# A change to a kernel

A Trainium2 kernel in raw Bass. Each change is traced through the code before it is run; then its result is given, and at the end why.

## The inputs

From the reference program:

~~~python
kernel_name = 'mk_seq_preln_d1_jaxref_r4_3fe075'
~~~

The reference program's inputs, by name, type and shape:

~~~text
L0_attn_inputs: float32 [16, 512, 256]
L0_attn_W_qkv: float32 [256, 4096]
L0_attn_W_out: float32 [2048, 256]
L0_ffn_U1: float32 [256, 64]
L0_ffn_V1: float32 [64, 1024]
L0_ffn_b1: float32 [1024]
L0_ffn_U2: float32 [1024, 64]
L0_ffn_V2: float32 [64, 256]
L0_ffn_b2: float32 [256]
~~~

## The kernel

This version passes the check below. Parts that the changes do not touch are left out, as marked.

~~~python
from contextlib import ExitStack
import concourse.bass as bass
from concourse import mybir
F32 = mybir.dt.float32
F16 = mybir.dt.float16
BF16 = mybir.dt.bfloat16
ALU = mybir.AluOpType
ACT = mybir.ActivationFunctionType
P = 128
D = 256
DC = D // P
S = 512
T = S // P
HD = 64
KV = 16
QD = 2 * KV * HD
KD = KV * HD
FF = 1024
FC = FF // P
RANK = 64
RING = 8
SEG = 5
AUG = 10
AUG0, MAX0 = 64, 96
ATT = 7
EPS = 1e-5
W_SCALE, WO_SCALE, FFN_SCALE = 16.0, 32.0, 8.0
Q_OUT = 1.0 / (W_SCALE * 8.0)
KV_OUT = 1.0 / W_SCALE
SCORE_BLOCKS = [[(0, 0, 0, 512)], [(1, 0, 0, 512)],
                [(0, 1, 0, 384), (0, 3, 384, 128)], [(1, 1, 0, 384), (1, 3, 384, 128)],
                [(0, 2, 0, 256), (1, 2, 256, 256)]]
P_AT = {(h, kt): (n, off) for n, blocks in enumerate(SCORE_BLOCKS) for h, kt, off, _ in blocks}
MAX_BLOCKS = [[(0, 3, 0)], [(0, 2, 0), (0, 0, 384)], [(0, 1, 0), (1, 1, 256)],
              [(1, 3, 0)], [(1, 2, 0), (1, 0, 384)]]
K_DMAS, Q_DMAS = 6, 4
MAX_SEG, K_SEG, V_SEG, O_SEG = 2, 0, 4, 4
OUT_RING, OUT_GROUP, OUT_LAG, OUT_SEG = 8, 4, 12, 4
X_LOAD = 1
# ... lines 40 to 44 left out
LN2_AT = {(9 + t, 2): t for t in range(T)}
LN2_T_AT = {(9 + t, 3): t for t in range(T)}
U1_AT = {(9 + t, 4): t for t in range(T)}
H_PAIRS = {(13, 1): 0, (15, 1): 1, (1, 1): 2, (3, 1): 3}
SPLIT_PAIRS = {(13, 2): 0, (15, 2): 1, (1, 2): 2, (3, 2): 3}
U2_PAIRS = {(14, 3): 0, (0, 3): 1, (2, 3): 2, (4, 3): 3}
QF_AT, Y_AT, STORE_AT = (5, 0), (5, 3), 5
X_PAIRS = {(15, 3): 0, (15, 4): 1}
def before(s, n, lag):
    return divmod(SEG * s + n - lag, SEG)
def q_segment(s):
    return 2 if s % 2 else 1
def q_lag(s):
    return 1
def k_lag(s):
    return 1
def v_lag(s):
    return 1 if s >= 8 else 0
SKIP_BANK = (6, 7)
# ... lines 64 to 92 left out
BANKS = 3
PROJ = {use: k % BANKS for k, use in enumerate(projection_order())}
MULTIPLES = (1, 2, 4, 8, 16, 32, 64, 80, 128, 192)
FREE = 1
FIRST, MID, LAST, TAIL = "first", "mid", "last", "tail"
def steps(mode):
    return range(STORE_AT + 1) if mode == TAIL else range(KV)
class Count:
    def __init__(self, i, regs=None, times=1, plus=0):
        self.i, self.regs, self.times, self.plus = i, regs, times, plus
    def __add__(self, n):
        return Count(self.i, self.regs, self.times, self.plus + n)
    __radd__ = __add__
    def __sub__(self, n):
        return self + -n
    def __mul__(self, n):
        return Count(self.i, self.regs, self.times * n, self.plus * n)
    __rmul__ = __mul__
    def __gt__(self, n):
        return bool(self.regs) or self.value() > n
    def value(self):
        return self.i * self.times + self.plus
def out_use(s):
    return (s - OUT_LAG) % KV // OUT_GROUP, (s - OUT_LAG) % KV % OUT_GROUP
def out_before(i, s):
    kv = s - ATT - 1
    return 16 * i + (kv - OUT_RING) // OUT_GROUP * OUT_GROUP + OUT_GROUP
def out_in(mode, s):
    return mode in (FIRST, MID) if s >= OUT_LAG else mode in (MID, LAST)
def in_stage(mode, s, lag):
    return s >= lag if mode == FIRST else s < lag if mode == LAST else mode == MID
def layer(nc, x, w_qkv, w_out, u1, v1, b1, u2, v2, b2, k_aug, q_aug, ident_d, ident_b_d, causal_d, out):
    B = x.shape[0]
    ctx = ExitStack()
    with ctx:
        def sb(name, shape, dt):
            return ctx.enter_context(nc.sbuf_tensor(name, shape, dt))
        def psum(name):
            return ctx.enter_context(nc.psum_tensor(name, [P, 512], F32))
        def sem(name):
            return ctx.enter_context(nc.semaphore(name))
        wqkv = [sb(f"wqkv_{p}", [P, DC, QD + 2 * KD], F16) for p in ("hi", "lo")]
        wo = [sb(f"wo_{p}", [P, KV, D], F16) for p in ("hi", "lo")]
# ... lines 136 to 159 left out
        ot = sb("o_t", [P, OUT_RING, 2, S], F16)
# ... lines 161 to 166 left out
        bst = sb("bn_stats", [P, T, 6], F32)
        agg = sb("bn_aggr", [P, T, 2], F32)
# ... lines 169 to 171 left out
        xacc = sb("x_acc", [P, T, D], F32)
        x2 = sb("x2_rows", [P, T, D], F32)
        bst2 = sb("bn_stats2", [P, T, 6], F32)
        agg2 = sb("bn_aggr2", [P, T, 2], F32)
        veps2 = sb("var_eps2", [P, T], F32)
# ... lines 177 to 179 left out
        h_f = sb("h_f32", [P, 2, S], F32)
        q_sum = sb("ffn_q_sum", [P, S], F32)
# ... lines 182 to 185 left out
        score_bank = [psum("scores0"), psum("scores1")]
        max_bank = [psum("max_scores0"), psum("max_scores1")]
        o_bank = psum("o_acc")
        proj_bank = [psum(f"proj{b}") for b in range(BANKS)]
# ... lines 190 to 192 left out
        xres_in, y_out = [sem(f"xres_in{t}") for t in range(T)], sem("y_out")
# ... lines 194 to 197 left out
        ot_in = [sem("ot_in0"), sem("ot_in1")]
        pe_scores, pe_max, pe_av, pe_m = sem("pe_scores"), sem("pe_max"), sem("pe_av"), sem("pe_m")
        pe_ln1, pe_ln2, pe_q, pe_k, pe_v = sem("pe_ln1"), sem("pe_ln2"), sem("pe_q"), sem("pe_k"), sem("pe_v")
        pe_op, pe_pp, pe_h, pe_u2, pe_y = sem("pe_op"), sem("pe_pp"), sem("pe_h"), sem("pe_u2"), sem("pe_y")
        hi_q, hi_k, hi_v, hi_o, hi_m = sem("hi_q"), sem("hi_k"), sem("hi_v"), sem("hi_o"), sem("hi_m")
        hi_ln1, hi_ln2, hi_pp, hi_qf = sem("hi_ln1"), sem("hi_ln2"), sem("hi_pp"), sem("hi_qf")
        exp_done, hi_p, lo_p = sem("exp_done"), sem("hi_p"), sem("lo_p")
        gelu_done, hi_h, lo_h = sem("gelu_done"), sem("hi_h"), sem("lo_h")
        u_acc = sem("ffn_q_sum_done")
        max_done, lo_q, lo_k, lo_v, lo_o, lo_m = sem("max_done"), sem("lo_q"), sem("lo_k"), sem("lo_v"), sem("lo_o"), sem("lo_m")
# ... lines 208 to 211 left out
        acc_done, st2, ag2, ve2, rs2, x2n_done = sem("acc_done"), sem("ln2_stats"), sem("ln2_aggr"), sem("ln2_veps"), sem("ln2_rstd"), sem("ln2_done")
        gate = sem("gate")
        block = ctx.enter_context(nc.Block())
        def at(count):
            if not isinstance(count, Count):
                return count
            if not count.regs:
                return count.value()
            if not count.plus:
                return count.regs[count.times]
            count.regs["eng"].reg_add(count.regs["target"], count.regs[count.times], count.plus)
            return count.regs["target"]
        def max_place(s, n):
            return max_bank[(SEG * s + n) % 2], 2
        def iterations(name, eng, body):
            body(Count(0), FIRST)
            for i in range(1, B):
                body(Count(i), MID)
            body(Count(B), LAST)
            body(Count(B + 1), TAIL)
        def ffn_batch(i, s):
            return i - 1 if s >= 8 else i - 2
        def ffn_in(i, s):
            return 0 <= ffn_batch(i, s).value() < B
        def x_src(b):
            return x[b].rearrange("(t p) d -> p t d", p=P)
        @block.sync
        def _(sp):
            sp.sem_inc(y_out, FREE)
            stage = [qa, qb]
            sp.dma_start(xt[:, :, :], x_src(0)).then_inc(x_in, 16)
# ... lines 243 to 324 left out
        def _(pe):
# ... lines 326 to 329 left out
            def mm(out_ap, lhs, rhs, start, stop):
                return nc.tensor.matmul(out_ap, lhs, rhs, start=start, stop=stop, skip_group_check=True)
            def split_mm(out_ap, lhs, rhs, first=True, last=True):
                mm(out_ap, lhs[1], rhs[0], first, False)
                mm(out_ap, lhs[0], rhs[1], False, False)
                return mm(out_ap, lhs[0], rhs[0], False, last)
            pe.wait_ge(ident_in, 16)
            def transpose_x(b, pair):
                bank = proj_bank[PROJ["x", pair]]
                if pair == 0:
                    pe.wait_ge(xn_done, at(T * (b + 1)))
                for c in range(DC):
                    for t in range(2):
                        col = (c * 2 + t) * P
                        last = nc.tensor.transpose(bank[:, col:col + P], xt[:, 2 * pair + t, c * P:(c + 1) * P], ident[:, :])
                last.then_inc(pe_ln1, 1)
# ... lines 346 to 349 left out
            def body(i, mode):
                def next_proj(use, semaphore, count):
                    b = PROJ[use]
                    if b in proj_free:
                        read, times = proj_free[b]
                        pe.wait_ge(read, at(times))
                    proj_free[b] = (semaphore, count)
                    return proj_bank[b]
                def scores(s, n):
                    a = i * KV + s - ATT
                    r = (s - ATT) % RING
                    if n == 0:
                        if (s - ATT) % 4 == 0:
                            q4 = (s - ATT) // 4
                            pe.wait_ge(m_in[q4 % 2], at(32 * (2 * i + q4 // 2 + 1)))
                    if SEG * a + n - 1 > 0:
                        pe.wait_ge(exp_done, at(SEG * a + n - 1))
                    bank = score_bank[(SEG * s + n) % 2]
                    for h, kt, off, width in SCORE_BLOCKS[n]:
                        keys = slice(kt * P, (kt + 1) * P)
                        o = bank[:, off:off + width]
                        mm(o, ka[:, r, keys], qa[:, r, h, kt * P:S], True, False)
                        mm(o[:, 0:P], causal[:, S - P:S], ident_b[:, :], False, False)
                        last = mm(o, kb[:, r, keys], qb[:, r, h, kt * P:S], False, True)
                    last.then_inc(pe_scores, 1)
# ... lines 375 to 391 left out
                def transpose_max(s):
                    gr = i * 4 + (s - 6) // 4
                    bank = next_proj(("max", s), lo_m, gr + 1)
                    pe.wait_ge(max_done, at(4 * SEG * (gr + 1)))
                    nc.tensor.transpose(bank[0:8 * T, 0:P], mcol[:, (s - 6) // 4 % 2, :, :].rearrange("p c t -> p (c t)"),
                                        ident[:, :]).then_inc(pe_m, 1)
# ... lines 398 to 416 left out
                def project(bank, col, semaphore):
                    for c in range(DC):
                        last = split_mm(bank[:, :], [w[:, c, col:col + P] for w in wqkv],
                                        [v[:, c, :] for v in xnt], c == 0, c == DC - 1)
                    last.then_inc(semaphore, 1)
                def project_v(s):
                    t, half = s % 8, s // 8
                    bank = next_proj(("v", s), lo_v, i * 8 + half * 4 + t + 1)
                    col = QD + KD + half * 512
                    for c in range(DC):
                        last = split_mm(bank[:, :], [v[:, c, t * P:(t + 1) * P] for v in xnt],
                                        [w[:, c, col:col + 512] for w in wqkv], c == 0, c == DC - 1)
                    last.then_inc(pe_v, 1)
                def project_out(s):
                    group, t = out_use(s)
                    bank = next_proj(("out", s), acc_done, 16 * i + s - OUT_LAG + 1)
                    if t == 0:
                        for slot in range(2):
                            pe.wait_ge(ot_in[slot], at(16 * (8 * i + (s - OUT_LAG) // 2 + 2)))
                    for k in range(OUT_GROUP):
                        kv = OUT_GROUP * group + k
                        last = split_mm(bank[:, 0:D], [ot[:, kv % OUT_RING, part, t * P:(t + 1) * P] for part in range(2)],
                                        [w[:, kv, :] for w in wo], k == 0, k == OUT_GROUP - 1)
                    last.then_inc(pe_op, 1)
                def transpose_x2(t):
                    u = (i - 1) * 4 + t
                    bank = next_proj(("ln2", t), lo_ln2, u + 1)
                    pe.wait_ge(x2n_done, at(u + 1))
                    for c in range(DC):
                        last = nc.tensor.transpose(bank[:, c * P:(c + 1) * P], x2n[:, c * P:(c + 1) * P], ident[:, :])
                    last.then_inc(pe_ln2, 1)
                def ffn_p(t):
                    u = (i - 1) * 4 + t
                    bank = next_proj(("p", t), lo_pp, u + 1)
                    pe.wait_ge(lo_ln2, at(u + 1))
                    for c in range(DC):
                        last = split_mm(bank[0:RANK, 0:P], [w[:, c, :] for w in u1s],
                                        [v[:, c, :] for v in x2nt], c == 0, c == DC - 1)
                    last.then_inc(pe_pp, 1)
                def ffn_h(f, pair):
                    for c in (2 * pair, 2 * pair + 1):
                        bank = next_proj(("h", c), gelu_done, f * FC + c + 1)
                        if c == 0:
                            pe.wait_ge(lo_pp, at(4 * (f + 1)))
                        mm(bank[:, :], v1s[1][:, c * P:(c + 1) * P], pp[:, :], True, False)
                        mm(bank[:, :], v1s[0][:, c * P:(c + 1) * P], pp[:, :], False, True).then_inc(pe_h, 1)
                def ffn_u2(f, pair):
                    bank = next_proj(("u", pair), u_acc, f * 4 + pair + 1)
                    for c in (2 * pair, 2 * pair + 1):
                        pe.wait_ge(hi_h, at(f * FC + c + 1))
                        mm(bank[:, :], u2s[:, c, :], h_hi[:, c % 2, :], c % 2 == 0, False)
                        pe.wait_ge(lo_h, at(f * FC + c + 1 + FREE))
                        mm(bank[:, :], u2s[:, c, :], h_lo[:, c % 2, :], False, c % 2 == 1).then_inc(pe_u2, 1)
                def ffn_y(f, pair):
                    bank = next_proj(("y", pair), y_done, 2 * f + pair + 1 + FREE)
                    if pair == 0:
                        pe.wait_ge(lo_qf, at(f + 1 + FREE))
                    for t in range(2):
                        tok = slice((2 * pair + t) * P, (2 * pair + t + 1) * P)
                        last = split_mm(bank[:, t * D:(t + 1) * D], [qf_hi[:, tok], qf_lo[:, tok]],
                                        [v[:, :] for v in v2s])
                    last.then_inc(pe_y, 1)
                for s in steps(mode):
                    if mode == FIRST and s == 2:
# ... lines 481 to 483 left out
                        pe.wait_ge(const_in, 64)
                    if mode == FIRST and s == 8:
                        pe.wait_ge(set_done, 1)
                    for n in range(SEG):
                        if in_stage(mode, s, ATT):
                            scores(s, n)
                        if (s, n) in H_PAIRS and ffn_in(i, s):
                            ffn_h(ffn_batch(i, s), H_PAIRS[s, n])
                        if n == MAX_SEG and s % 4 == 2 and in_stage(mode, s, 6):
                            transpose_max(s)
                        if in_stage(mode, s, 2):
                            max_scores(s, n)
                        if (s, n) in X_PAIRS and mode in (FIRST, MID):
                            pair = X_PAIRS[s, n]
                            next_proj(("x", pair), lo_ln1, 2 * (i + 1) + pair + 1)
                            transpose_x(i + 1, pair)
                        if n == K_SEG and s % 2 == 1 and mode in (FIRST, MID):
                            pair = (s - 1) // 2
                            project(next_proj(("k", s), lo_k, i * (KV // 2) + pair + 1), QD + pair * P, pe_k)
                        if n == OUT_SEG and out_in(mode, s):
                            project_out(s)
                        if n == q_segment(s) and mode in (FIRST, MID):
                            if s == 0:
                                pe.wait_ge(lo_ln1, at(2 * (i + 1)))
                            project(next_proj(("q", s), lo_q, i * KV + s + 1), s * P, pe_q)
                        if n in (1, 3) and in_stage(mode, s, ATT + 1):
# ... lines 510 to 513 left out
                            project_v(s)
                        if (s, n) in U1_AT and mode != FIRST:
                            ffn_p(U1_AT[s, n])
                        if (s, n) == Y_AT and ffn_in(i, s):
                            ffn_y(ffn_batch(i, s), 0)
                            ffn_y(ffn_batch(i, s), 1)
                        if (s, n) in U2_PAIRS and ffn_in(i, s):
                            ffn_u2(ffn_batch(i, s), U2_PAIRS[s, n])
            iterations("pe", pe, body)
        @block.scalar
        def _(act):
            def copy(out_ap, in_ap, scale=1.0):
                return nc.scalar.activation(out_ap, in_ap, ACT.Copy, scale=scale)
            for c, stage in enumerate((qa, qb)):
# ... lines 528 to 530 left out
            def high_x(b, pair):
                act.wait_ge(pe_ln1, at(2 * b + pair + 1))
                copy(xnt[0][:, :, pair * 256:(pair + 1) * 256],
                     proj_bank[PROJ["x", pair]][:, :].rearrange("p (c q) -> p c q", c=DC)).then_inc(hi_ln1, 1)
            high_x(0, 0)
            high_x(0, 1)
            act.wait_ge(w_in[2], 32)
            for half in range(2):
                last = copy(wo[0][:, half * KV // 2:(half + 1) * KV // 2, :], staged_wo[half], WO_SCALE)
            last.then_inc(split_hi, 1)
            act.wait_ge(w_in[3], 96)
            small = p_hi[:, :, :, :].rearrange("p a b c -> p (a b c)").bitcast(F32)
# ... lines 543 to 548 left out
            def body(i, mode):
                def proj(*use):
                    return proj_bank[PROJ[use]]
                def exponentiate(s, n):
                    count = SEG * (i * KV + s - ATT) + n
                    act.wait_ge(pe_scores, at(count + 1))
                    back = 2 if s == 0 and n < 2 else 3
                    if count - back + 1 > 0:
                        act.wait_ge(lo_p, at(count - back + 1))
                    k = SEG * s + n
                    nc.scalar.activation(p_f[:, k % 3, :], score_bank[k % 2][:, :], ACT.Exp).then_inc(exp_done, 1)
                def high_p(s, n):
                    a = i * KV + s - ATT
                    act.wait_ge(exp_done, at(SEG * a + n + 1))
                    if n == 0:
                        if 2 * (a - 1) > 0:
                            act.wait_ge(pe_av, at(2 * (a - 1)))
                    k = (SEG * s + n) % (SEG * KV)
                    copy(p_hi[:, s % 2, n, :], p_f[:, k % 3, :]).then_inc(hi_p, 1)
                def high_k(s):
                    act.wait_ge(pe_k, at(i * (KV // 2) + (s + 1) // 2))
                    landed = K_DMAS * 16 * (2 * i + (s - 3) // RING + 1)
                    if landed > 0:
                        act.wait_ge(kdup_in[(s - 3) % RING // 2], at(landed))
                    copy(ks[0][:, :], proj("k", s)[:, :], KV_OUT).then_inc(hi_k, 1)
                def high_q(s):
                    g = i * KV + s
                    act.wait_ge(pe_q, at(g + 1))
                    landed = Q_DMAS * 16 * (2 * i + (s - 2) // RING + 1)
                    if landed > 0:
                        act.wait_ge(qdup_in[(s - 2) % RING], at(landed))
                    copy(qs[0][:, s % 2, :], proj("q", s)[:, :], Q_OUT).then_inc(hi_q, 1)
                for s in steps(mode):
# ... lines 582 to 584 left out
                    for n in range(SEG):
# ... lines 586 to 627 left out
                        if mode != FIRST:
                            if (s, n) in LN2_T_AT:
                                u = (i - 1) * 4 + LN2_T_AT[s, n]
                                act.wait_ge(pe_ln2, at(u + 1 + FREE))
                                act.wait_ge(pe_pp, at(u + FREE))
                                copy(x2nt[0][:, :, :], proj("ln2", LN2_T_AT[s, n])[:, 0:D].rearrange("p (c q) -> p c q", c=DC)).then_inc(hi_ln2, 1)
                        if ffn_in(i, s):
                            f = ffn_batch(i, s)
                            if (s, n) in H_PAIRS:
                                for c in (2 * H_PAIRS[s, n], 2 * H_PAIRS[s, n] + 1):
                                    act.wait_ge(pe_h, at(f * FC + c + 1 + FREE))
                                    act.wait_ge(lo_h, at(f * FC + max(c - 1, 0) + FREE))
                                    nc.scalar.activation(h_f[:, c % 2, :], proj("h", c)[:, :], ACT.Gelu_apprx_tanh,
                                                         bias=b1c[:, c:c + 1], scale=1.0 / FFN_SCALE).then_inc(gelu_done, 1)
                            if (s, n) == QF_AT:
                                act.wait_ge(u_acc, at((f + 1) * 4))
                                copy(qf_hi, q_sum[:, :], 1.0 / FFN_SCALE).then_inc(hi_qf, 1)
                        if n == V_SEG and s % 8 < 4 and mode in (FIRST, MID):
                            t, half = s % 8, s // 8
                            act.wait_ge(pe_v, at(i * 8 + half * 4 + t + 1))
                            if 2 * (i * KV + (0 if half else -8)) > 0:
                                act.wait_ge(pe_av, at(2 * (i * KV + (0 if half else -8))))
                            copy(v_hi[:, t, half * 8:(half + 1) * 8, 0:HD],
                                 proj("v", s)[:, :].rearrange("p (k d) -> p k d", d=HD), KV_OUT).then_inc(hi_v, 1)
                        if (s, n) in U1_AT and mode != FIRST:
                            t = U1_AT[s, n]
                            act.wait_ge(pe_pp, at((i - 1) * 4 + t + 1 + FREE))
                            if t == 0:
                                act.wait_ge(pe_h, at((i - 1) * FC + FREE))
                            copy(pp[0:RANK, t * P:(t + 1) * P], proj("p", t)[0:RANK, 0:P], 1.0 / FFN_SCALE).then_inc(hi_pp, 1)
            iterations("act", act, body)
        @block.vector
        def _(dve):
            def low(out_ap, bank, high, scale):
                return nc.vector.scalar_tensor_tensor(out=out_ap, in0=bank, scalar=scale, in1=high,
                                                      op0=ALU.mult, op1=ALU.subtract)
# ... lines 664 to 703 left out
            def low_x(b, pair):
                dve.wait_ge(hi_ln1, at(2 * b + pair + 1))
                cols = slice(pair * 256, (pair + 1) * 256)
                low(xnt[1][:, :, cols], proj_bank[PROJ["x", pair]][:, :].rearrange("p (c q) -> p c q", c=DC),
                    xnt[0][:, :, cols], 1.0).then_inc(lo_ln1, 1)
# ... lines 709 to 711 left out
            def body(i, mode):
                def proj(*use):
                    return proj_bank[PROJ[use]]
                def maxima(s, n):
# ... lines 716 to 721 left out
                    for h, qt, off in MAX_BLOCKS[n]:
                        bank = max_place(s, n)[0][:, off:off + (qt + 1) * P]
                        col = 2 * ((s - 2) % 4) + h
                        last = nc.vector.tensor_tensor_reduce(
                            out=bank, in0=bank, in1=causal[:, (T - 1 - qt) * P:S], scale=1.0, scalar=-3e38,
                            op0=ALU.add, op1=ALU.max, accum_out=mcol[:, (s - 2) // 4 % 2, col, qt:qt + 1])
                    last.then_inc(max_done, 1)
                def add_out(to, s, of):
                    t = out_use(s)[1]
                    nc.vector.scalar_tensor_tensor(out=to[:, t, :], in0=proj("out", s)[:, 0:D], scalar=1.0 / WO_SCALE,
                                                   in1=of[:, t, :], op0=ALU.mult, op1=ALU.add).then_inc(acc_done, 1)
                def normalise(s, h):
                    a = i * KV + s - ATT - 1
                    dve.wait_ge(pe_av, at(2 * a + h + 1))
                    o = o_bank[:, 0:T * (HD + 1)].rearrange("p (t c) -> p t c", t=T)
                    nc.vector.reciprocal(rden[:, h, :], o[:, :, HD]).then_inc(recip_done, 1)
                    if h == 0:
                        if a > 1:
                            dve.wait_ge(lo_o, at(a - 1))
                    dve.wait_ge(recip_done, at(2 * a + h + 1))
                    nc.vector.tensor_tensor(o_f[:, (s - ATT - 1) % 2, :, h * HD:(h + 1) * HD], o[:, :, 0:HD],
                                            rden[:, h, :].unsqueeze(2).to_broadcast([P, T, HD]),
                                            ALU.mult).then_inc(o_done, 1)
                for s in steps(mode):
                    g = i * KV + s
                    for n in range(SEG):
# ... lines 748 to 768 left out
                        if n == K_SEG + k_lag(s) and s % 2 == 1 and mode in (FIRST, MID):
                            dve.wait_ge(hi_k, at(i * (KV // 2) + (s + 1) // 2))
                            low(ks[1][:, :], proj("k", s)[:, :], ks[0][:, :], KV_OUT).then_inc(lo_k, 1)
                        if n == q_segment(s) + q_lag(s) and mode in (FIRST, MID):
                            dve.wait_ge(hi_q, at(g + 1))
                            low(qs[1][:, s % 2, :], proj("q", s)[:, :], qs[0][:, s % 2, :], Q_OUT).then_inc(lo_q, 1)
                        if (s, n) in X_PAIRS and mode in (FIRST, MID):
                            low_x(i + 1, X_PAIRS[s, n])
                        if n == OUT_SEG and out_in(mode, s):
                            group, t = out_use(s)
                            dve.wait_ge(pe_op, at(16 * i + s - OUT_LAG + 1))
                            if group == 0:
                                dve.wait_ge(xres_in[t], at(16 * (i + 1)))
                                add_out(xacc, s, xacc)
                            elif group < KV // OUT_GROUP - 1:
                                add_out(xacc, s, xacc)
                            else:
                                if t == 0:
                                    dve.wait_ge(y_out, at(16 * (i - 1) + FREE))
                                add_out(x2, s, xacc)
                        if mode != FIRST:
                            if n == OUT_SEG and s in range(OUT_LAG - T, OUT_LAG):
                                t = out_use(s)[1]
                                u = (i - 1) * 4 + t
                                dve.wait_ge(acc_done, at(16 * i + s - OUT_LAG + 1))
                                nc.vector.bn_stats(bst2[:, t, :], x2[:, t, :]).then_inc(st2, 1)
                                dve.wait_ge(st2, at(u + 1))
                                dve.sem_inc(gate, 1)
                                nc.vector.bn_aggr(agg2[:, t, :], bst2[:, t, :]).then_inc(ag2, 1)
                                dve.wait_ge(ag2, at(u + 1))
                                nc.vector.tensor_scalar(veps2[:, t:t + 1], agg2[:, t, 1:2], EPS, None, ALU.add).then_inc(ve2, 1)
                            if (s, n) in LN2_T_AT:
                                u = (i - 1) * 4 + LN2_T_AT[s, n]
                                dve.wait_ge(hi_ln2, at(u + 1))
                                low(x2nt[1][:, :, :], proj("ln2", LN2_T_AT[s, n])[:, 0:D].rearrange("p (c q) -> p c q", c=DC),
                                    x2nt[0][:, :, :], 1.0).then_inc(lo_ln2, 1)
                        if ffn_in(i, s):
                            f = ffn_batch(i, s)
                            if (s, n) in SPLIT_PAIRS:
                                pair = SPLIT_PAIRS[s, n]
                                for c in (2 * pair, 2 * pair + 1):
                                    dve.wait_ge(gelu_done, at(f * FC + c + 1))
                                    if c >= 2:
                                        dve.wait_ge(pe_u2, at(f * FC + c - 1))
                                    elif c == 0:
                                        dve.wait_ge(pe_y, at(2 * f + FREE))
                                    nc.vector.tensor_copy(h_hi[:, c % 2, :], h_f[:, c % 2, :]).then_inc(hi_h, 1)
                            if (s, n) == QF_AT:
                                dve.wait_ge(hi_qf, at(f + 1))
                                low(qf_lo, q_sum[:, :], qf_hi, 1.0 / FFN_SCALE).then_inc(lo_qf, 1)
                            if (s, n) == Y_AT:
                                for pair in range(2):
                                    dve.wait_ge(pe_y, at(2 * f + pair + 1 + FREE))
                                    if pair == 0:
                                        dve.wait_ge(b2_done, at(4 * (f + 1)))
                                    rows = x2[:, 2 * pair:2 * pair + 2, :]
                                    nc.vector.scalar_tensor_tensor(out=rows, in0=proj("y", pair)[:, :].rearrange("p (t d) -> p t d", d=D),
                                                                   scalar=1.0 / FFN_SCALE, in1=rows, op0=ALU.mult,
                                                                   op1=ALU.add).then_inc(y_done, 1)
                        if n in (1, 3) and in_stage(mode, s, ATT + 1):
                            normalise(s, n // 2)
                        if (s, n) in U2_PAIRS and ffn_in(i, s):
                            f, pair = ffn_batch(i, s), U2_PAIRS[s, n]
                            dve.wait_ge(pe_u2, at(f * FC + 2 * pair + 2))
                            if pair == 0:
                                dve.wait_ge(lo_qf, at(f + FREE))
                                nc.vector.tensor_copy(q_sum[:, :], proj("u", 0)[:, :]).then_inc(u_acc, 1)
                            else:
                                dve.wait_ge(u_acc, at(f * 4 + pair))
                                nc.vector.tensor_tensor(q_sum[:, :], proj("u", pair)[:, :], q_sum[:, :],
                                                        ALU.add).then_inc(u_acc, 1)
                        if mode in (FIRST, MID):
                            if (s, n) in ST1_AT:
                                t = ST1_AT[s, n]
                                if t == 0:
                                    dve.wait_ge(x_in, at(16 * (i + 2)))
                                nc.vector.bn_stats(bst[:, t, :], xt[:, t, :]).then_inc(st1, 1)
                            if (s, n) in AG1_AT:
                                t = AG1_AT[s, n]
                                dve.wait_ge(st1, at(T * (i + 1) + t + 1))
                                dve.sem_inc(gate, 1)
                                nc.vector.bn_aggr(agg[:, t, :], bst[:, t, :]).then_inc(ag1, 1)
                            if (s, n) == VE1_AT:
                                dve.wait_ge(ag1, at(T * (i + 2)))
                                nc.vector.tensor_scalar(veps[:, :], agg[:, :, 1], EPS, None, ALU.add).then_inc(ve1, 1)
                            if (s, n) == NMR1_AT:
                                dve.wait_ge(rs1, at(i + 2))
# ... lines 856 to 866 left out
        def _(pool):
            pool.sem_inc(lo_h, FREE)
            pool.wait_ge(split_done, 1)
            def power1(b):
                pool.wait_ge(ve1, at(b + 1))
                nc.gpsimd.tensor_tensor(rstd[:, :], veps[:, :], nhalf[:, :], ALU.pow).then_inc(rs1, 1)
            power1(0)
            pool.wait_ge(rs1, 1)
            nc.gpsimd.memset(kb[HD:P, :, :].bitcast(F32), 0.0).then_inc(k_rows, 1)
            pool.wait_ge(k_rows, 1)
            nc.gpsimd.memset(kb[MAX0:MAX0 + 2, :, :], 1.0).then_inc(k_rows, 1)
            pool.wait_ge(k_rows, 2)
            pool.wait_ge(split_done, 3)
            nc.gpsimd.memset(qb[HD:P, :, :, :].bitcast(F32), 0.0).then_inc(zeroed, 1)
            pool.wait_ge(zeroed, 1)
            def body(i, mode):
                def low_p(count, slot, n, k):
                    pool.wait_ge(hi_p, at(count + 1))
                    nc.gpsimd.tensor_tensor(p_lo[:, slot, n, :], p_f[:, k % 3, :], p_hi[:, slot, n, :],
                                            ALU.subtract).then_inc(lo_p, 1)
                for s in steps(mode):
                    for n in range(SEG):
                        if n > 0 and in_stage(mode, s, ATT):
                            low_p(SEG * (i * KV + s - ATT) + n - 1, s % 2, n - 1, SEG * s + n - 1)
                        if n == 0 and in_stage(mode, s, ATT + 1):
                            low_p(SEG * (i * KV + s - ATT) - 1, (s - 1) % 2, SEG - 1, (SEG * s - 1) % (SEG * KV))
                        if n == 0 and in_stage(mode, s, ATT + 2):
                            slot = (s - ATT - 2) % 2
                            pool.wait_ge(hi_o, at(i * KV + s - ATT - 1))
                            nc.gpsimd.tensor_tensor(o_hl[:, slot, 1, :], o_f[:, slot, :, :].rearrange("p t c -> p (t c)"),
                                                    o_hl[:, slot, 0, :], ALU.subtract).then_inc(lo_o, 1)
                        if (s, n) == RS1_AT and mode in (FIRST, MID):
                            power1(i + 1)
                        if mode != FIRST:
                            if (s, n) in RSTD2_AT:
                                t = RSTD2_AT[s, n]
                                pool.wait_ge(ve2, at((i - 1) * 4 + t + 1))
                                nc.gpsimd.tensor_tensor(rstd2[:, t:t + 1], veps2[:, t:t + 1], nhalf[:, 0:1],
                                                        ALU.pow).then_inc(rs2, 1)
                            if before(s, n, 1) in LN2_AT:
                                t = LN2_AT[before(s, n, 1)]
                                pool.wait_ge(x2n_done, at((i - 1) * 4 + t + 1))
                                nc.gpsimd.tensor_tensor(x2[:, t, :], x2[:, t, :], b2b[:, :], ALU.add).then_inc(b2_done, 1)
                        if (s, n) in SPLIT_PAIRS and ffn_in(i, s):
                            f, pair = ffn_batch(i, s), SPLIT_PAIRS[s, n]
                            for c in (2 * pair, 2 * pair + 1):
                                    pool.wait_ge(hi_h, at(f * FC + c + 1))
                                    nc.gpsimd.tensor_tensor(h_lo[:, c % 2, :], h_f[:, c % 2, :], h_hi[:, c % 2, :],
                                                            ALU.subtract).then_inc(lo_h, 1)
            pool.wait_ge(const_in, 64)
            iterations("pool", pool, body)
_NAMES = ["L0_attn_inputs", "L0_attn_W_qkv", "L0_attn_W_out", "L0_ffn_U1", "L0_ffn_V1", "L0_ffn_b1",
# ... lines 919 to 929 left out
        part = sk.astype(np.float16).astype(np.float64)
# ... lines 931 to 944 left out
def kernel(**inputs):
# ... lines 946 to 954 left out
    for name, a in [(n, inputs[n]) for n in _NAMES] + list(consts.items()):
# ... lines 956 to 959 left out
        args.append(nc.dram_tensor(f"in_{name}", a.shape, _mybir.dt.from_np(a.dtype), kind="ExternalInput").ap())
    out = nc.dram_tensor("out_0", inputs["L0_attn_inputs"].shape, F32, kind="ExternalOutput").ap()
# ... lines 962 to 965 left out
~~~

## The check

Each version is built for the chip and then run in the instruction-level simulator with its race detector on. The run must end, and the outputs must be finite and agree with the reference within bounds. A version can fail by a data race, a semaphore race, a deadlock, NaN or inf, wrong values, a read of memory that it has not written, or a refusal by the build. The simulator fills memory that was never written with NaN and refuses most reads of bytes that still belong to an earlier tile. The race detector takes semaphore waits and drains, with what follows from them, as order. Queue order serves between TensorE's matmuls and transposes, except in the row-tile case below; on another engine it does not order a compute instruction's write after an earlier compute instruction's read, whatever the distance. It also counts as data races, when nothing orders them, two engines on one PSUM bank and 32-partition quadrant, reads included; two matmuls from different row tiles of one tiling mode into one bank and quadrant; and two Pool instructions in which different Q7 cores both read or both write the same 16 partitions, the cores being counted from each operand's start partition. A wait on an engine's compute instruction covers its earlier compute instructions. Most reads of SBUF or PSUM bytes last written under another tensor's name are refused, padding included.

## Change 1, to the kernel above

~~~diff
--- before.py
+++ after.py
@@ -48,6 +48,9 @@
 H_PAIRS = {(13, 1): 0, (15, 1): 1, (1, 1): 2, (3, 1): 3}
 SPLIT_PAIRS = {(13, 2): 0, (15, 2): 1, (1, 2): 2, (3, 2): 3}
 U2_PAIRS = {(14, 3): 0, (0, 3): 1, (2, 3): 2, (4, 3): 3}
+END_H_PAIRS = {(13, 1): 0, (14, 1): 1, (15, 1): 2, (0, 1): 3}
+END_SPLIT_PAIRS = {(13, 2): 0, (14, 2): 1, (15, 2): 2, (0, 2): 3}
+END_U2_PAIRS = {(14, 3): 0, (15, 3): 1, (0, 3): 2, (1, 3): 3}
 QF_AT, Y_AT, STORE_AT = (5, 0), (5, 3), 5
 X_PAIRS = {(15, 3): 0, (15, 4): 1}
 def before(s, n, lag):
@@ -233,6 +236,22 @@
             return i - 1 if s >= 8 else i - 2
         def ffn_in(i, s):
             return 0 <= ffn_batch(i, s).value() < B
+        def at_end(f):
+            return f.value() == B - 1
+        def h_pairs(i, s):
+            return {} if not ffn_in(i, s) else END_H_PAIRS if at_end(ffn_batch(i, s)) else H_PAIRS
+        def split_pairs(i, s):
+            return {} if not ffn_in(i, s) else END_SPLIT_PAIRS if at_end(ffn_batch(i, s)) else SPLIT_PAIRS
+        def u2_pairs(i, s):
+            return {} if not ffn_in(i, s) else END_U2_PAIRS if at_end(ffn_batch(i, s)) else U2_PAIRS
+        def h_place(f, c):
+            return max_bank[c % 2] if at_end(f) else proj_bank[PROJ["h", c]]
+        def u_place(f, pair):
+            return score_bank[pair % 2] if at_end(f) else proj_bank[PROJ["u", pair]]
+        def out_place(mode, s):
+            if mode == LAST and s >= OUT_LAG - T:
+                return (max_bank + score_bank)[out_use(s)[1]]
+            return proj_bank[PROJ["out", s]]
         def x_src(b):
             return x[b].rearrange("(t p) d -> p t d", p=P)
         @block.sync
@@ -438,6 +457,21 @@
                         last = split_mm(bank[:, 0:D], [ot[:, kv % OUT_RING, part, t * P:(t + 1) * P] for part in range(2)],
                                         [w[:, kv, :] for w in wo], k == 0, k == OUT_GROUP - 1)
                     last.then_inc(pe_op, 1)
+                def project_out_end():
+                    pe.wait_ge(max_done, SEG * KV * B)
+                    pe.wait_ge(exp_done, SEG * KV * B)
+                    pe.wait_ge(ot_in[0], 16 * 8 * B)
+                    pe.wait_ge(ot_in[1], 16 * (8 * B - 1))
+                    for k in range(OUT_GROUP):
+                        kv = KV - OUT_GROUP + k
+                        if k == OUT_GROUP - 1:
+                            pe.wait_ge(ot_in[1], 16 * 8 * B)
+                        for t in range(T):
+                            last = split_mm(out_place(LAST, OUT_LAG - T + t)[:, 0:D],
+                                            [ot[:, kv % OUT_RING, part, t * P:(t + 1) * P] for part in range(2)],
+                                            [w[:, kv, :] for w in wo], k == 0, k == OUT_GROUP - 1)
+                            if k == OUT_GROUP - 1:
+                                last.then_inc(pe_op, 1)
                 def transpose_x2(t):
                     u = (i - 1) * 4 + t
                     bank = next_proj(("ln2", t), lo_ln2, u + 1)
@@ -455,13 +489,27 @@
                     last.then_inc(pe_pp, 1)
                 def ffn_h(f, pair):
                     for c in (2 * pair, 2 * pair + 1):
-                        bank = next_proj(("h", c), gelu_done, f * FC + c + 1)
+                        if at_end(f):
+                            bank = h_place(f, c)
+                            if c < 2:
+                                pe.wait_ge(acc_done, at(16 * (f + 1)))
+                            else:
+                                pe.wait_ge(gelu_done, at(f * FC + c - 1))
+                        else:
+                            bank = next_proj(("h", c), gelu_done, f * FC + c + 1)
                         if c == 0:
                             pe.wait_ge(lo_pp, at(4 * (f + 1)))
                         mm(bank[:, :], v1s[1][:, c * P:(c + 1) * P], pp[:, :], True, False)
                         mm(bank[:, :], v1s[0][:, c * P:(c + 1) * P], pp[:, :], False, True).then_inc(pe_h, 1)
                 def ffn_u2(f, pair):
-                    bank = next_proj(("u", pair), u_acc, f * 4 + pair + 1)
+                    if at_end(f):
+                        bank = u_place(f, pair)
+                        if pair < 2:
+                            pe.wait_ge(acc_done, at(16 * (f + 1)))
+                        else:
+                            pe.wait_ge(u_acc, at(f * 4 + pair - 1))
+                    else:
+                        bank = next_proj(("u", pair), u_acc, f * 4 + pair + 1)
                     for c in (2 * pair, 2 * pair + 1):
                         pe.wait_ge(hi_h, at(f * FC + c + 1))
                         mm(bank[:, :], u2s[:, c, :], h_hi[:, c % 2, :], c % 2 == 0, False)
@@ -487,8 +535,8 @@
                     for n in range(SEG):
                         if in_stage(mode, s, ATT):
                             scores(s, n)
-                        if (s, n) in H_PAIRS and ffn_in(i, s):
-                            ffn_h(ffn_batch(i, s), H_PAIRS[s, n])
+                        if (s, n) in h_pairs(i, s):
+                            ffn_h(ffn_batch(i, s), h_pairs(i, s)[s, n])
                         if n == MAX_SEG and s % 4 == 2 and in_stage(mode, s, 6):
                             transpose_max(s)
                         if in_stage(mode, s, 2):
@@ -500,7 +548,9 @@
                         if n == K_SEG and s % 2 == 1 and mode in (FIRST, MID):
                             pair = (s - 1) // 2
                             project(next_proj(("k", s), lo_k, i * (KV // 2) + pair + 1), QD + pair * P, pe_k)
-                        if n == OUT_SEG and out_in(mode, s):
+                        if n == OUT_SEG and mode == LAST and s == OUT_LAG - T:
+                            project_out_end()
+                        elif n == OUT_SEG and out_in(mode, s) and not (mode == LAST and s > OUT_LAG - T):
                             project_out(s)
                         if n == q_segment(s) and mode in (FIRST, MID):
                             if s == 0:
@@ -517,8 +567,8 @@
                         if (s, n) == Y_AT and ffn_in(i, s):
                             ffn_y(ffn_batch(i, s), 0)
                             ffn_y(ffn_batch(i, s), 1)
-                        if (s, n) in U2_PAIRS and ffn_in(i, s):
-                            ffn_u2(ffn_batch(i, s), U2_PAIRS[s, n])
+                        if (s, n) in u2_pairs(i, s):
+                            ffn_u2(ffn_batch(i, s), u2_pairs(i, s)[s, n])
             iterations("pe", pe, body)
         @block.scalar
         def _(act):
@@ -633,11 +683,12 @@
                                 copy(x2nt[0][:, :, :], proj("ln2", LN2_T_AT[s, n])[:, 0:D].rearrange("p (c q) -> p c q", c=DC)).then_inc(hi_ln2, 1)
                         if ffn_in(i, s):
                             f = ffn_batch(i, s)
-                            if (s, n) in H_PAIRS:
-                                for c in (2 * H_PAIRS[s, n], 2 * H_PAIRS[s, n] + 1):
+                            if (s, n) in h_pairs(i, s):
+                                pair = h_pairs(i, s)[s, n]
+                                for c in (2 * pair, 2 * pair + 1):
                                     act.wait_ge(pe_h, at(f * FC + c + 1 + FREE))
                                     act.wait_ge(lo_h, at(f * FC + max(c - 1, 0) + FREE))
-                                    nc.scalar.activation(h_f[:, c % 2, :], proj("h", c)[:, :], ACT.Gelu_apprx_tanh,
+                                    nc.scalar.activation(h_f[:, c % 2, :], h_place(f, c)[:, :], ACT.Gelu_apprx_tanh,
                                                          bias=b1c[:, c:c + 1], scale=1.0 / FFN_SCALE).then_inc(gelu_done, 1)
                             if (s, n) == QF_AT:
                                 act.wait_ge(u_acc, at((f + 1) * 4))
@@ -728,8 +779,30 @@
                     last.then_inc(max_done, 1)
                 def add_out(to, s, of):
                     t = out_use(s)[1]
-                    nc.vector.scalar_tensor_tensor(out=to[:, t, :], in0=proj("out", s)[:, 0:D], scalar=1.0 / WO_SCALE,
+                    nc.vector.scalar_tensor_tensor(out=to[:, t, :], in0=out_place(mode, s)[:, 0:D], scalar=1.0 / WO_SCALE,
                                                    in1=of[:, t, :], op0=ALU.mult, op1=ALU.add).then_inc(acc_done, 1)
+                def residual(s):
+                    group, t = out_use(s)
+                    dve.wait_ge(pe_op, at(16 * i + s - OUT_LAG + 1))
+                    if group == 0:
+                        dve.wait_ge(xres_in[t], at(16 * (i + 1)))
+                        add_out(xacc, s, xacc)
+                    elif group < KV // OUT_GROUP - 1:
+                        add_out(xacc, s, xacc)
+                    else:
+                        if t == 0:
+                            dve.wait_ge(y_out, at(16 * (i - 1) + FREE))
+                        add_out(x2, s, xacc)
+                def statistics(s):
+                    t = out_use(s)[1]
+                    u = (i - 1) * 4 + t
+                    dve.wait_ge(acc_done, at(16 * i + s - OUT_LAG + 1))
+                    nc.vector.bn_stats(bst2[:, t, :], x2[:, t, :]).then_inc(st2, 1)
+                    dve.wait_ge(st2, at(u + 1))
+                    dve.sem_inc(gate, 1)
+                    nc.vector.bn_aggr(agg2[:, t, :], bst2[:, t, :]).then_inc(ag2, 1)
+                    dve.wait_ge(ag2, at(u + 1))
+                    nc.vector.tensor_scalar(veps2[:, t:t + 1], agg2[:, t, 1:2], EPS, None, ALU.add).then_inc(ve2, 1)
                 def normalise(s, h):
                     a = i * KV + s - ATT - 1
                     dve.wait_ge(pe_av, at(2 * a + h + 1))
@@ -775,28 +848,17 @@
                         if (s, n) in X_PAIRS and mode in (FIRST, MID):
                             low_x(i + 1, X_PAIRS[s, n])
                         if n == OUT_SEG and out_in(mode, s):
-                            group, t = out_use(s)
-                            dve.wait_ge(pe_op, at(16 * i + s - OUT_LAG + 1))
-                            if group == 0:
-                                dve.wait_ge(xres_in[t], at(16 * (i + 1)))
-                                add_out(xacc, s, xacc)
-                            elif group < KV // OUT_GROUP - 1:
-                                add_out(xacc, s, xacc)
+                            if mode == LAST and s >= OUT_LAG - T:
+                                if s == OUT_LAG - T:
+                                    for k in range(T):
+                                        residual(s + k)
+                                    for k in range(T):
+                                        statistics(s + k)
                             else:
-                                if t == 0:
-                                    dve.wait_ge(y_out, at(16 * (i - 1) + FREE))
-                                add_out(x2, s, xacc)
+                                residual(s)
+                                if s in range(OUT_LAG - T, OUT_LAG) and mode != FIRST:
+                                    statistics(s)
                         if mode != FIRST:
-                            if n == OUT_SEG and s in range(OUT_LAG - T, OUT_LAG):
-                                t = out_use(s)[1]
-                                u = (i - 1) * 4 + t
-                                dve.wait_ge(acc_done, at(16 * i + s - OUT_LAG + 1))
-                                nc.vector.bn_stats(bst2[:, t, :], x2[:, t, :]).then_inc(st2, 1)
-                                dve.wait_ge(st2, at(u + 1))
-                                dve.sem_inc(gate, 1)
-                                nc.vector.bn_aggr(agg2[:, t, :], bst2[:, t, :]).then_inc(ag2, 1)
-                                dve.wait_ge(ag2, at(u + 1))
-                                nc.vector.tensor_scalar(veps2[:, t:t + 1], agg2[:, t, 1:2], EPS, None, ALU.add).then_inc(ve2, 1)
                             if (s, n) in LN2_T_AT:
                                 u = (i - 1) * 4 + LN2_T_AT[s, n]
                                 dve.wait_ge(hi_ln2, at(u + 1))
@@ -804,8 +866,8 @@
                                     x2nt[0][:, :, :], 1.0).then_inc(lo_ln2, 1)
                         if ffn_in(i, s):
                             f = ffn_batch(i, s)
-                            if (s, n) in SPLIT_PAIRS:
-                                pair = SPLIT_PAIRS[s, n]
+                            if (s, n) in split_pairs(i, s):
+                                pair = split_pairs(i, s)[s, n]
                                 for c in (2 * pair, 2 * pair + 1):
                                     dve.wait_ge(gelu_done, at(f * FC + c + 1))
                                     if c >= 2:
@@ -827,15 +889,15 @@
                                                                    op1=ALU.add).then_inc(y_done, 1)
                         if n in (1, 3) and in_stage(mode, s, ATT + 1):
                             normalise(s, n // 2)
-                        if (s, n) in U2_PAIRS and ffn_in(i, s):
-                            f, pair = ffn_batch(i, s), U2_PAIRS[s, n]
+                        if (s, n) in u2_pairs(i, s):
+                            f, pair = ffn_batch(i, s), u2_pairs(i, s)[s, n]
                             dve.wait_ge(pe_u2, at(f * FC + 2 * pair + 2))
                             if pair == 0:
                                 dve.wait_ge(lo_qf, at(f + FREE))
-                                nc.vector.tensor_copy(q_sum[:, :], proj("u", 0)[:, :]).then_inc(u_acc, 1)
+                                nc.vector.tensor_copy(q_sum[:, :], u_place(f, 0)[:, :]).then_inc(u_acc, 1)
                             else:
                                 dve.wait_ge(u_acc, at(f * 4 + pair))
-                                nc.vector.tensor_tensor(q_sum[:, :], proj("u", pair)[:, :], q_sum[:, :],
+                                nc.vector.tensor_tensor(q_sum[:, :], u_place(f, pair)[:, :], q_sum[:, :],
                                                         ALU.add).then_inc(u_acc, 1)
                         if mode in (FIRST, MID):
                             if (s, n) in ST1_AT:
@@ -907,8 +969,8 @@
                                 t = LN2_AT[before(s, n, 1)]
                                 pool.wait_ge(x2n_done, at((i - 1) * 4 + t + 1))
                                 nc.gpsimd.tensor_tensor(x2[:, t, :], x2[:, t, :], b2b[:, :], ALU.add).then_inc(b2_done, 1)
-                        if (s, n) in SPLIT_PAIRS and ffn_in(i, s):
-                            f, pair = ffn_batch(i, s), SPLIT_PAIRS[s, n]
+                        if (s, n) in split_pairs(i, s):
+                            f, pair = ffn_batch(i, s), split_pairs(i, s)[s, n]
                             for c in (2 * pair, 2 * pair + 1):
                                     pool.wait_ge(hi_h, at(f * FC + c + 1))
                                     nc.gpsimd.tensor_tensor(h_lo[:, c % 2, :], h_f[:, c % 2, :], h_hi[:, c % 2, :],
~~~

### Trace

**Step 1. Hunks in order.**
- New tables `END_H_PAIRS`, `END_SPLIT_PAIRS`, `END_U2_PAIRS` give a denser schedule for the last FFN batch.
- New selectors: `h_place` gives `max_bank[c % 2]`, `u_place` gives `score_bank[pair % 2]`, and `out_place` gives the four banks max0, max1, scores0, scores1.
- PE: `project_out_end` does the last output group at once. `ffn_h` and `ffn_u2` take new banks and waits, and call sites use the new tables.
- ACT: Gelu reads `h_place`.
- DVE: `add_out` reads `out_place`. `residual` and `statistics` are factored out and batched at LAST, s=8. The splits and `q_sum` adds follow the new tables.
- Pool: the split uses the new table.

**Step 2. Which trips change.** `ffn_batch` is i-1 for s>=8, else i-2. At LAST (i=B), s<8 gives B-2 and the old tables; s>=8 gives B-1 and the END tables. TAIL (i=B+1) has s=0..5 and batch B-1. `(0,1)`, `(0,2)`, `(0,3)` and `(1,3)` therefore fire only in TAIL. FIRST with s>=8 gives -1 and an empty dict. Each pair 0..3 occurs once on every engine.

**Step 3. Are the four output banks free at LAST (8,4)?** `scores` runs for s<7 and max stage work for s<2. `maxima` increments `max_done` once a segment, 16*5 a batch, so `pe.wait_ge(max_done, SEG * KV * B)` is the full 80B. `exp_done` also totals 80B. The exponentials read the score banks and the maxima read the max banks, so both waits close the old readers.

**Step 4. The `ot` waits.** The old t=0 wait was 16*(8B + (-4)//2 + 2) = 128B on both semaphores. Now `ot_in[1]` first needs 16*(8B-1), and 128B before kv=15. With slots by kv parity, as the `o_hl` slot on Pool, kv 12 and 14 use semaphore 0, kv 13 is the seventh on semaphore 1, and kv 15 the eighth. Could a partial eighth DMA fill the seventh's count? The DMA issue and high-half lines are left out (`body`). The kept code's group 0 wait of 32 per slot likewise needs successive DMAs of a slot ordered, so the printed lines give no new doubt.

**Step 5. Accumulation.** k is outside t, but each t has its own bank, and `first` is k==0, so no start clears another group's bits. `pe_op` rises from 16B-4 to 16B in order of t, after each bank's last matmul. `residual(s+k)` waits 16B-3 .. 16B and reads the same indices `out_use(8+t)[1]` = t. Operands are PSUM plus one SBUF tensor, legal for DVE.

**Step 6. Skipped `next_proj` calls.** `PROJ` is fixed by the order table. `proj_free` then holds the last real user of each bank, so later ln2, p and y uses wait on their real readers.

**Step 7. FFN bank reuse.** h: c=0,1 wait `acc_done` 16B, after DVE read max0 and max1. c=2 waits `gelu_done` 8f+1, which is Gelu c=0 in the same bank; c=7 waits 8f+6, Gelu c=5. u: pairs 0 and 1 wait 16B; pair 2 waits `u_acc` 4f+1, pair 3 waits 4f+2. These are exactly the previous readers.

**Step 8. Deadlock over the dense schedule?** DVE (14,2), c=2, waits `pe_u2` 8f+1, produced by PE at (14,3). PE reaches it after h pair 1, which needs only Gelu c=0,1. u pair 0 needs `hi_h` and `lo_h` from (13,2). PE (15,1), c=5, needs Gelu c=3, whose `lo_h` wait is 8f+2+FREE, met from (13,2). PE (15,3) needs the (14,2) splits. DVE (15,2) needs `pe_u2` 8f+3 and 8f+4 from PE (15,3), which does not need DVE (15,2). TAIL repeats this: PE (0,3) needs splits from (15,2) and `u_acc` from (14,3); PE (1,3) needs `u_acc` from (15,3). Each edge goes backward in work, so no cycle forms. QF at (5,0) follows (1,3).

**Step 9. Split buffers.** `h_hi[c%2]` is rewritten after `pe_u2` f*8+c-1, an increment on the later h_lo matmul of c-2. Pool's `h_lo` write waits `hi_h`, which inherits it. `h_f` is rewritten after `lo_h` of c-2. All three hold at the new spacing.

**Step 10. Batched statistics.** Each `x2[:, t]` is written by `residual`, then `acc_done` is waited, then `st2` and `ag2`. Columns of `bst2`, `agg2` and `veps2` are separate. Reads from the previous batch precede its y, which DVE awaited at (5,3). `y_out` at t=0 covers the store for all four t. Pool's `ve2` counts for t=1, 2 and 3 only arrive earlier.

**Step 11. Waits lost between DVE adds.** `residual(11)` reads `xacc[:, 3]`, written by the add at LAST (7,4), count 16B-4. Formerly `statistics(8)` stood between them with its `acc_done` wait 16B-3, covering that add. Now DVE waits only on `pe_op` and `y_out`. Does `pe_op` carry it? PE at (8,4) waits `max_done`, `exp_done` and `ot_in`. The last normalise feeding `ot_in` is at (7,3), just before that add, so it is not carried. `xacc[:, 2]`, from (6,4), may be alike.

**Step 12. Weight of step 11.** It is a read after a write on one in-order engine, not a write after a read. Three adds, 8, 9 and 10, stand between, and DVE also stalls for `pe_op`. The Trainium skill's Vector page finds an immediately following dependent read stale, and one intervening DVE op removes it. The check's "whatever the distance" concerns writes after reads. Values therefore should be right; a detector demanding a semaphore here would call it a data race. Step 10's claim covers `x2` only; this is the remaining exposure.

**Step 13. Forecast.** Bank reuse, counts and order all close. The riskiest new bank access is PE writing score and max banks for the last output group, closed by the 80B waits. The residual doubt is the same-engine `xacc` read, spaced by three operations. A pass is more likely; failing that, a data race.

Verdict before the run: it passes the check (chance of passing: 66 in 100).

### Result

The version failed with a data race.

~~~text
RaceCondition: Single-core race (core 0)
READ(x_acc) without proper synchronization with prior op WRITE(x_acc) which is DVE instruction #6752, but this READ is only synchronized with DVE instructions through #6751.
Prior Instruction I-61953 : DVE TensorScalarPtr wait:S[pe_op]>=252 out=[dt.float32@x_acc_set+768:[[1024, 128], [1, 256]]] in=[dt.float32@proj0_set:[[512, 128], [1, 256]], 0.03125, dt.float32@x_acc_set+768:[[1024, 128], [1, 256]]] op0=AluOpType.mult reverse0=False op1=AluOpType.add reverse1=False apply_transpose=False is_tensor_scalar_addr=False is_scalar_tensor_tensor=True is_tensor_tensor_scan=False negate_second_output=False  update:S[acc_done]++1
Current Instruction I-61962 : DVE TensorScalarPtr wait:S[pe_op]>=256 out=[dt.float32@x2_rows_set+768:[[1024, 128], [1, 256]]] in=[dt.float32@scores1_set:[[512, 128], [1, 256]], 0.03125, dt.float32@x_acc_set+768:[[1024, 128], [1, 256]]] op0=AluOpType.mult reverse0=False op1=AluOpType.add reverse1=False apply_transpose=False is_tensor_scalar_addr=False is_scalar_tensor_tensor=True is_tensor_tensor_scan=False negate_second_output=False  update:S[acc_done]++1
~~~

## Trying a fix

Step 11 found this fault: I-61953 is the (7,4) add into `xacc[:, 3]`, I-61962 is `residual(11)`, and order reaches only #6751. A repair must make DVE wait for `acc_done` 16B-4, that add's own increment (252, with B = 16), before the batch; this covers all four `xacc` rows.

~~~diff
--- before.py
+++ after.py
@@ -851,4 +851,5 @@
                             if mode == LAST and s >= OUT_LAG - T:
                                 if s == OUT_LAG - T:
+                                    dve.wait_ge(acc_done, at(16 * i - T))
                                     for k in range(T):
                                         residual(s + k)
~~~

The add at LAST (7,4) raises `acc_done` to 16B-4, and the new wait stands behind it in DVE's own queue, so it cannot deadlock. Later increments come from DVE after the wait, so they cannot race with it. No memory or count changes. The remaining risk is a fault that this one hid, in the left-out lines around LN2 or in the denser FFN schedule in the score and max banks; the printed waits there look complete. Chance of passing: 86 in 100.

The patched version passed the check.

The run confirms that the patch cures the fault and uncovers no second one; the version was not run on a chip. The batching and the denser schedule stay. "A repair must make DVE wait for `acc_done` 16B-4, that add's own increment" is too strong as to place and count: 16B-3 just before `residual(11)` would also cover the add. The chosen place makes the first three adds wait as well, which `xacc[:, 3]` does not need.

## Why change 1 failed

By the check's statement, the detector takes semaphore waits and drains as order; queue order serves between TensorE's matmuls and transposes, except in the row-tile case, and on another engine it does not order a compute instruction's write after an earlier compute instruction's read. The message shows that this holds for a DVE read after a DVE write too. Before the change, `statistics(8)`'s `acc_done` wait stood ahead of the t=3 read. On a chip, the Trainium skill's Vector page measured that one intervening DVE op removes the stale read, and here three stand between.

The trace in hindsight. Step 11 found the pair and the lost wait, and step 12 then made too little of them: "It is a read after a write on one in-order engine, not a write after a read." It allowed that a detector demanding a semaphore would call it a data race, but the forecast of a pass leaned on DVE queue order being accepted. The "whatever the distance" clause does not exempt reads after writes, and the skill's observation about an intervening op bears on the chip, not on the detector. Step 13's "Bank reuse, counts and order all close" is therefore false as to order, and contradicts the doubt it goes on to state.

Step 11's doubt that "`xacc[:, 2]`, from (6,4), may be alike" is not borne out. That add comes before the normalise at (7,3), whose result is awaited through `ot_in` before `pe_op` rises, and the detector reached the read for t=3 without stopping at the one for t=2. The deciding counts and waits of steps 3, 5 and 7 hold in the patched version.

To carry over. When per-item waits are gathered after a batch of DVE operations, check for each operand which wait or drain before its read still covers its last writer. Judge that by the detector's rule of waits and drains, separately from what the chip tolerates.
